# A change to a kernel

A Trainium2 kernel in raw Bass. Each change is traced through the code before it is run; then its result is given, and at the end why.

## The inputs

From the reference program:

~~~python
kernel_name = 'mk_decoder_preln_d2_seqx_r4_6d35db'
~~~

The reference program's inputs, by name, type and shape:

~~~text
x: float32 [16, 256, 256]
ctx_1024: float32 [16, 77, 256]
mask_BxS2_bk1: bool [16, 77]
mask_SxS2_bk1: bool [256, 77]
L0_attn_w_qkv: float32 [256, 768]
L0_attn_b_qkv: float32 [768]
L0_attn_w_out: float32 [256, 256]
L0_attn_b_out: float32 [256]
L0_xattn_Wq: float32 [256, 256]
L0_xattn_bq: float32 [256]
L0_xattn_Wk: float32 [256, 256]
L0_xattn_bk: float32 [256]
L0_xattn_Wv: float32 [256, 256]
L0_xattn_bv: float32 [256]
L0_xattn_Wo: float32 [256, 256]
L0_xattn_bo: float32 [256]
L0_ffn_w1: float32 [8, 256, 512]
L0_ffn_b1: float32 [8, 512]
L0_ffn_w2: float32 [8, 512, 512]
L0_ffn_b2: float32 [8, 512]
L0_ffn_w3: float32 [8, 512, 256]
L0_ffn_b3: float32 [8, 256]
L0_ffn_gate_w: float32 [256, 8]
L0_ffn_gate_b: float32 [8]
L1_attn_Wq: float32 [256, 256]
L1_attn_Wk: float32 [256, 256]
L1_attn_Wv: float32 [256, 256]
L1_attn_Wo: float32 [256, 256]
L1_xattn_Wq: float32 [256, 256]
L1_xattn_bq: float32 [256]
L1_xattn_Wk: float32 [256, 256]
L1_xattn_bk: float32 [256]
L1_xattn_Wv: float32 [256, 256]
L1_xattn_bv: float32 [256]
L1_xattn_Wo: float32 [256, 256]
L1_xattn_bo: float32 [256]
L1_ffn_w_gate: float32 [768, 256]
L1_ffn_w_up: float32 [768, 256]
L1_ffn_w_down: float32 [256, 768]
~~~

## The kernel

This version passes the check below. Parts that the changes do not touch are left out, as marked.

~~~python
import concourse.bass as bass
from concourse import mybir
from contextlib import ExitStack, contextmanager
F32 = mybir.dt.float32
F32R = mybir.dt.float32r
BF16 = mybir.dt.bfloat16
I16 = mybir.dt.int16
U16 = mybir.dt.uint16
U8 = mybir.dt.uint8
I32 = mybir.dt.int32
U32 = mybir.dt.uint32
ALU = mybir.AluOpType
ACT = mybir.ActivationFunctionType
AX = mybir.AxisListType
B, S, D = 16, 256, 256
S2 = 77
S2P = S2 + 1
H = 16
HD = D // H
P = 128
KC = D // P
ST = S // P
TILES = B * ST
EPS = 1e-5
MASKED = -float(2 ** 100)
# ... lines 26 to 40 left out
def inverse_deviation(nc, pool, ln, par, chain, n, done):
    nc.gpsimd.tensor_tensor(ln["var_eps"][par][:], ln["mv"][par][:, :, 1], ln["eps"][:], ALU.add).then_inc(chain, 1)
    pool.wait_ge(chain, n + 1)
    nc.gpsimd.tensor_tensor(ln["rstd"][par][:], ln["var_eps"][par][:], ln["half"][:], ALU.pow).then_inc(done, 1)
def gate(engine, passed):
    engine.sem_inc(passed, 1)
def layernorm_tiles(sb):
    ln = {n: [sb(f"{n}{i}", [P, ST] + rest, F32) for i in range(2)]
          for n, rest in (("stats", [6]), ("mv", [2]), ("var_eps", []), ("rstd", []))}
    ln |= {n: sb(n, [P, ST], F32) for n in ("eps", "half")}
    return ln
def statistics(nc, dve, ln, par, rows, bn, passed, stat, b):
    for s in range(ST):
        op = nc.vector.bn_stats(ln["stats"][par][:, s, :], rows(b, s))
    op.then_inc(bn, 1)
    dve.wait_ge(bn, b + 1)
    gate(dve, passed)
    for s in range(ST):
        op = nc.vector.bn_aggr(ln["mv"][par][:, s, :], ln["stats"][par][:, s, :])
    op.then_inc(stat, 1)
def normalise(nc, ln, par, rows, out, normed, b):
    for s in range(ST):
        op = nc.vector.tensor_scalar(out[:, s, :], rows(b, s), ln["mv"][par][:, s, 0:1],
                                     ln["rstd"][par][:, s:s + 1], ALU.subtract, ALU.mult)
    op.then_inc(normed, 1)
GROUP = {"window": 1, "causal": 1, "cross_pad": 2, "cross_mask": 2}
# ... lines 67 to 72 stand in the diff
        self.cross = kind in ("cross_pad", "cross_mask")
        self.biased = w["bq"] is not None
        self.nk = S2 if self.cross else S
        self.nkc = S2P if self.cross else S
        self.ktiles = 1 if self.cross else ST
        self.krows = S2 if self.cross else P
        self.pairs = GROUP[kind]
        self.groups = PAIRS_H // self.pairs
        if kind == "window":
            w1 = P + R
            self.direct = [(0, 0, w1, 0), (1, S - w1, w1, w1)]
            self.shifted = [(0, 0, w1, 0), (1, S - w1, w1, w1)]
        elif kind == "causal":
            self.direct = [(1, 0, S, 0), (0, 0, P, S)]
            self.shifted = [(1, P, P, 0), (0, 0, S, P)]
        else:
            self.direct = [(0, 0, S2P, 0), (1, 0, S2P, S2P)]
            self.shifted = [(0, 0, S, 0)]
        self.width1 = sum(n for _, _, n, _ in self.direct)
        self.width2 = sum(n for _, _, n, _ in self.shifted)
R = 32
def attention(nc, layers_in, x_sb, q_pair, k_pair, v_aug, ident, selects, eye):
    NL = len(layers_in)
    N = NL * B
    STEPS = N + 3
    tag = layers_in[0].kind
    with ExitStack() as ctx:
        def sb(name, shape, dt):
            return ctx.enter_context(nc.sbuf_tensor(f"{tag}_{name}", shape, dt))
        def pb(name, shape):
            return ctx.enter_context(nc.psum_tensor(f"{tag}_{name}", shape, F32))
        sem = ctx.enter_context(semaphores(nc, tag))
        prob = sb("prob", [P, 2, 2, 2, S + P], F32)
        ln = layernorm_tiles(sb)
        xn = [sb(f"xn{i}", [P, ST, D], F32) for i in range(2)]
        xT = sb("xT", [P, KC, S], F32)
# ... lines 109 to 114 stand in the diff
        o_aug = sb("o_aug", [P, 4, S], F32)
        recip = sb("recip", [P, ST * H], F32)
        o_tok = sb("o_tok", [P, ST, H, HD], F32)
        oT = sb("oT", [P, KC, S], F32)
        ones_row = sb("ones_row", [1, P], F32)
        bv_wide = sb("bv_wide", [P, KC, P], F32)
        for L in layers_in:
            k = L.kind
            L.wq, L.wk, L.wv, L.wo = (sb(f"{k}_{n}", [P, KC, D], F32) for n in ("wq", "wk", "wv", "wo"))
            L.bq, L.bk, L.bv = (sb(f"{k}_{n}", [P, KC], F32) for n in ("bq", "bk", "bv"))
            L.bo = sb(f"{k}_bo", [1, D], F32)
            L.out_bias = sb(f"{k}_out_bias", [P, D], F32)
            if L.cross:
# ... lines 128 to 147 stand in the diff
                L.padT_u8 = sb("padT_u8", [S2, B], U8)
                L.pad_rows = sb("pad_rows", [P, B, S2P], F32R)
                L.padT = sb("padT", [S2, B], F32)
                L.pad_now = [sb(f"pad_now{i}", [P, S2P], F32R) for i in range(2)]
        ps1 = pb("ps1", [P, 2, 512])
        ps2 = pb("ps2", [P, 2, 512])
        pso = pb("pso", [P, 2, 512])
        misc = pb("misc", [P, 2, 512])
        loaded = sem("loaded")
        consts = sem("consts")
        scaled = sem("scaled")
        halved = sem("halved")
# ... lines 160 to 165 left out
        dve_passed = sem("dve_passed")
# ... lines 167 to 190 left out
        m_lo = sem("m_lo")
        m_mm = sem("m_mm")
        m_ev = sem("m_ev")
        s2_mm = sem("s2_mm")
        expd = sem("expd")
        pv_mm = sem("pv_mm")
        o_ev = sem("o_ev")
        o_mm = sem("o_mm")
        recip_done = sem("recip_done")
        o_norm = sem("o_norm")
        oT_mm = sem("oT_mm")
        oT_ev = sem("oT_ev")
# ... lines 203 to 209 stand in the diff
        xT_ps = bank(0).rearrange("p (k t) -> p k t", k=KC)
        q_ps = bank(1).rearrange("p (k t) -> p k t", k=KC)
        o_heads = misc[:, :, :].rearrange("p s (h d) -> p (s h) d", d=VW)
        rows_of = (slice(0, 64), slice(64, 128))
        STACK_DMAS = 8
        def k_ps(L):
            return bank(0)[:, 0:KC * L.nk].rearrange("p (k t) -> p k t", k=KC)
        def v_ps(L):
            return bank(1)[:, 0:L.ktiles * D].rearrange("p (k h d) -> p (k h) d", k=L.ktiles, d=HD)
        def steps(engine, step):
            for r in range(NL):
                if r == 0:
# ... lines 222 to 230 left out
        def layer_at(ref, lag=0):
            return layers_in[(ref - lag) // B]
        def before(t, ref, lag):
            r = (ref - lag) // B
            return sum(L.groups for L in layers_in[0:r]) * B + (t - lag - r * B) * layers_in[r].groups
# ... lines 236 to 249 left out
        with nc.Block() as block:
            @block.sync
            def _(sp):
# ... lines 253 to 258 left out
                for L in layers_in:
# ... lines 260 to 265 left out
                                sp.dma_start(tile[:], w[name].rearrange("(k p) -> p k", p=P)).then_inc(loaded, 16)
                        sp.dma_start(L.bo[:], w["bo"].rearrange("(o n) -> o n", o=1)).then_inc(loaded, 16)
                    if L.kind == "cross_mask":
                        sp.dma_start(L.mask_u8[:], L.masks.rearrange("(s p) k -> p s k", p=P)).then_inc(loaded, 16)
                        with nc.allow_non_contiguous_dma(reason="a small mask, transposed"):
                            sp.dma_start(L.maskT_u8[:], L.masks.rearrange("q k -> k q")).then_inc(loaded, 16)
                    if L.kind == "cross_pad":
                        flat = L.masks.rearrange("b k -> (b k)").rearrange("(o n) -> o n", o=1)
                        for row in (0, 64):
                            sp.dma_start(L.pad_u8[row:row + 1].rearrange("p b k -> p (b k)"), flat).then_inc(loaded, 16)
                        with nc.allow_non_contiguous_dma(reason="a small mask, transposed"):
                            sp.dma_start(L.padT_u8[:], L.masks.rearrange("b k -> k b")).then_inc(loaded, 16)
                if n_half:
# ... lines 279 to 291 stand in the diff
                        return
                    nk = layer_at(ref).nk
                    for hf in range(2):
                        if hf == 0:
                            sp.wait_ge(q_lo, t + 1)
                            sp.wait_ge(q_hi, t + 1)
                        if active(ref, 2):
                            C = layer_at(ref, 2)
                            sp.wait_ge(s2_mm, before(t, ref, 2) + C.groups // 2 * (hf + 1))
                        elif active(ref, 1):
                            sp.wait_ge(s1_mm, layer_at(ref, 1).groups // 2 * hf + 1)
                        pairs = slice(4 * hf, 4 * hf + 4)
                        for n in range(4):
                            rows = slice(n, n + 4 * 31 + 1, 4)
                            sp.dma_start(q_pair[par][rows, pairs, :].bitcast(F32),
                                         q_parts[par][:, n % 2, hf, :].bitcast(F32)).then_inc(stacked[hf], 16)
                        if hf == 0:
                            sp.wait_ge(k_lo, t + 1)
                            sp.wait_ge(k_hi, t + 1)
                        for n in range(4):
                            rows = slice(n, n + 4 * 31 + 1, 4)
                            sp.dma_start(k_pair[par][rows, pairs, 0:nk].bitcast(F32),
                                         k_parts[par][:, n // 2, hf, 0:nk].bitcast(F32)).then_inc(stacked[hf], 16)
                steps(sp, step)
            @block.gpsimd
            def _(pool):
                nc.gpsimd.memset(ones_row[:], 1.0)
                nc.gpsimd.memset(m_cols[:].bitcast(F32), 0.0)
                nc.gpsimd.memset(m_rows[:].bitcast(F32), 0.0)
                for L in layers_in:
# ... lines 322 to 328 stand in the diff
                        nc.gpsimd.memset(L.pad_rows[:].bitcast(F32), 0.0)
                nc.gpsimd.memset(ln["eps"][:], EPS)
                nc.gpsimd.memset(ln["half"][:], -0.5).then_inc(pool_chain, 1)
                pool.wait_ge(pool_chain, 1)
                selected = 0
                for L in layers_in:
                    if L.kind == "window":
                        w1 = P + R
                        for first, off in ((0, 0), (w1, R)):
                            m = L.mask_nat[0][:, first:first + w1]
                            nc.gpsimd.affine_select(out=m, in_=m, compare_op=ALU.is_ge, fill=MASKED,
                                                    base=R - off, pattern=[[1, w1]], channel_multiplier=-1)\
                              .then_inc(pool_chain, 1)
                            selected += 1
                            pool.wait_ge(pool_chain, 1 + selected)
                            nc.gpsimd.affine_select(out=m, in_=m, compare_op=ALU.is_ge, fill=MASKED,
                                                    base=R + off, pattern=[[-1, w1]], channel_multiplier=1)\
                              .then_inc(pool_chain, 1)
# ... lines 347 to 354 stand in the diff
                pool.sem_inc(consts, 1)
                def layernorm(t, ref):
                    pool.wait_ge(stat, t + 1)
                    inverse_deviation(nc, pool, ln, ref % 2, pool_chain, 1 + selected + t, scaled_by)
                def add_bias(t, ref):
                    pool.wait_ge(normed, t + 1)
                    pool.wait_ge(bias_done, len(with_bias))
                    gate(pool, pool_passed)
                    L = layer_at(ref)
                    row = in_x(t, ref)
                    for s in range(ST):
                        op = nc.gpsimd.tensor_tensor(row(t, s), row(t, s), L.out_bias[:], ALU.add)
                    op.then_inc(biased, 1)
                def step(t, ref):
                    par = ref % 2
                    if active(ref, 0):
                        L = layer_at(ref)
                        if L.cross:
                            if ref >= 2:
                                pool.wait_ge(v_mm, t - 1)
                                gate(pool, pool_passed)
# ... lines 376 to 381 left out
                    if active(ref, 0) and layer_at(ref).kind == "cross_pad":
# ... lines 383 to 385 left out
                        gate(pool, pool_passed)
                        nc.gpsimd.tensor_copy(L.pad_now[par][:], L.pad_rows[:, bass.ds(item(t, ref), 1), :].squeeze(1))\
                          .then_inc(pad_ready, 1)
                    if active(ref, 0):
# ... lines 390 to 392 left out
                        gate(pool, pool_passed)
# ... lines 394 to 401 left out
            def _(dve):
                n = 0
                for L in crosses:
                    for t in range(CTX_TILES):
# ... lines 406 to 408 left out
                        nc.vector.tensor_copy(L.ctxT[:, :, t * P:t * P + cols],
                                              ps1[:, t % 2, 0:KC * P].rearrange("p (k t) -> p k t", k=KC)[:, :, 0:cols])\
# ... lines 411 to 413 left out
                for L in layers_in:
# ... lines 415 to 417 left out
                    if L.kind == "cross_mask":
                        nc.vector.tensor_scalar(L.mask_nat[0][:].rearrange("p (s k) -> p s k", s=ST)[:, :, 0:S2],
                                                L.mask_u8[:], -1.0, -MASKED, ALU.add, ALU.mult)
                        nc.vector.tensor_scalar(L.mask_nat[1][0:S2, :], L.maskT_u8[:], -1.0, -MASKED, ALU.add, ALU.mult)
                    if L.kind == "cross_pad":
                        for row in (0, 64):
                            nc.vector.tensor_scalar(L.pad_rows[row:row + 1, :, 0:S2], L.pad_u8[row:row + 1],
                                                    -1.0, -MASKED, ALU.add, ALU.mult)
                        nc.vector.tensor_scalar(L.padT[:], L.padT_u8[:], -1.0, -MASKED, ALU.add, ALU.mult)
                nc.vector.memset(recip[:], 0.0).then_inc(scaled, 1)
                dve.wait_ge(scaled, 1)
                for n, L in enumerate(with_bias):
                    if n:
                        dve.wait_ge(bias_mm, n)
                    nc.vector.tensor_copy(bv_wide[:], L.bv[:].unsqueeze(2).to_broadcast([P, KC, P])).then_inc(scaled, 1)
                    dve.wait_ge(bias_mm, n + 1)
                    nc.vector.tensor_copy(L.out_bias[:], bank(n)[:, 0:D]).then_inc(bias_done, 1)
                def low_part(parts, psum, bias, high, done, t, nk):
                    dve.wait_ge(high, t + 1)
                    for k in range(KC):
                        op = nc.vector.scalar_tensor_tensor(parts[:, 1, k, 0:nk], psum[:, k, :], bias[:, k:k + 1],
                                                            parts[:, 0, k, 0:nk].bitcast(F32), ALU.add, ALU.subtract)
                    op.then_inc(done, 1)
                def split_max(t, ref, lag, hf):
                    i = t - lag
                    n = i * 2 + hf
                    L = layer_at(ref, lag)
                    dve.wait_ge(s1_max, before(t, ref, lag) + L.groups // 2 * (hf + 1))
                    if ref - lag >= 1:
                        dve.wait_ge(m_mm, n - 1)
                    cols = m_cols[:, hf].rearrange("p s c -> p c s")
                    for ab in range(2):
                        op = nc.vector.tensor_copy(cols[:, 64 * ab:64 * ab + 4, :], m_tok[:, hf, ab])
                    op.then_inc(m_hi, 1)
                    dve.wait_ge(m_hi, n + 1)
                    for ab in range(2):
                        op = nc.vector.tensor_tensor(cols[:, 64 * ab + 4:64 * ab + 8, :], m_tok[:, hf, ab],
                                                     cols[:, 64 * ab:64 * ab + 4, :].bitcast(F32), ALU.subtract)
                    op.then_inc(m_lo, 1)
                def row_max(t, ref, i):
                    L = layer_at(ref, 1)
                    if i % L.pairs:
# ... lines 460 to 471 stand in the diff
                            ps1[:, :, 0:2 * L.width1].rearrange("p a (j k) -> p a j k", j=2 * ST)[:, :, :, 0:S2], AX.X)
                    op.then_inc(s1_max, 1)
                def add_output(t, ref, lag):
                    d = t - lag
                    dve.wait_ge(proj_mm, d + 1)
                    if layer_at(ref, lag).biased:
                        dve.wait_ge(biased, biased_upto(d, ref - lag))
                    x = x_at(d, ref - lag)
                    nc.vector.tensor_tensor(x, x, bank(1).rearrange("p (s n) -> p s n", s=ST), ALU.add).then_inc(added, 1)
                def biased_upto(d, dref):
                    r = dref // B
                    return d + 1 - B * sum(not L.biased for L in layers_in[0:r])
                def stats(t, ref):
                    if ref >= B:
                        dve.wait_ge(added, t - B + 1)
                    statistics(nc, dve, ln, ref % 2, in_x(t, ref), bn, dve_passed, stat, t)
                def step(t, ref):
# ... lines 489 to 491 left out
                    for i in range(PAIRS_H):
                        if i == 6 and active(ref, 3):
                            dve.wait_ge(o_mm, t - 2)
                            nc.vector.reciprocal(recip[:].unsqueeze(2), o_heads[:, :, HD:HD + 1]).then_inc(recip_done, 1)
                            dve.wait_ge(recip_done, t - 2)
                            nc.vector.tensor_tensor(o_tok[:].rearrange("p s h d -> p (s h) d"), o_heads[:, :, 0:HD],
                                                    recip[:].unsqueeze(2).to_broadcast([P, ST * H, HD]), ALU.mult)\
# ... lines 499 to 507 left out
                        if i == 3 and active(ref, 0):
                            L = layer_at(ref)
                            low_part(k_parts[par], k_ps(L), L.bk, k_hi, k_lo, t, L.nk)
# ... lines 511 to 529 left out
            def _(act):
                def high_part(parts, psum, bias, mm, done, t, nk):
                    act.wait_ge(mm, t + 1)
                    for k in range(KC):
                        op = nc.scalar.activation(parts[:, 0, k, 0:nk], psum[:, k, :], ACT.Identity, bias=bias[:, k:k + 1])
                    op.then_inc(done, 1)
                def max_rows(t, lag, hf):
                    act.wait_ge(m_mm, (t - lag) * 2 + hf + 1)
                    nc.scalar.activation(m_rows[0:MAXW, hf, :], bank(0)[0:MAXW, 0:S], ACT.Copy).then_inc(m_ev, 1)
                def exponentials(t, ref, i):
                    L = layer_at(ref, 2)
                    if i % L.pairs:
# ... lines 542 to 544 left out
                    act.wait_ge(s2_mm, before(t, ref, 2) + i // L.pairs + 1)
                    if i % 2 == 0 and not (ref - 2 == 0 and qd < 2):
                        act.wait_ge(pv_mm, c * NQ + qd - 1)
                    if L.cross:
# ... lines 549 to 553 left out
                    if L.kind == "cross_pad":
                        gate(act, act_passed)
# ... lines 556 to 561 left out
                def step(t, ref):
                    par = ref % 2
                    for i in range(PAIRS_H):
# ... lines 565 to 582 left out
                        if i == 1 and active(ref, 0):
                            L = layer_at(ref)
                            if active(ref, 2):
                                for hf in range(2):
                                    act.wait_ge(stacked[hf], (t - 1) * 16 * STACK_DMAS)
                            high_part(q_parts[par], q_ps, L.bq, q_mm, q_hi, t, S)
                        if i == 2 and active(ref, 0):
                            L = layer_at(ref)
                            high_part(k_parts[par], k_ps(L), L.bk, k_mm, k_hi, t, L.nk)
                steps(act, step)
            @block.tensor
            def _(pe):
                n = 0
                for L in crosses:
                    if n == 0:
                        pe.wait_ge(ctx_loaded, 32 * len(crosses))
                    for t in range(CTX_TILES):
# ... lines 600 to 602 left out
                        for k in range(KC):
                            op = nc.tensor.transpose(ps1[:, t % 2, k * P:k * P + cols],
# ... lines 605 to 614 left out
                        nc.tensor.matmul(bank(n)[:, 0:D], bv_wide[:, k, :], L.wo[:, k, :], start=(k == 0), stop=False)
                    nc.tensor.matmul(bank(n)[:, 0:D], ones_row[:], L.bo[:], start=False, stop=True).then_inc(bias_mm, 1)
                if with_bias:
                    pe.wait_ge(bias_done, len(with_bias))
                if n_half:
                    pe.wait_ge(halved, 16 * n_half)
                def scores(t, ref, i):
                    L = layer_at(ref, 1)
                    if i % L.pairs:
                        return
                    par = (ref - 1) % 2
                    if i % 4 == 0:
# ... lines 627 to 644 stand in the diff
                        for ab in range(2):
                            rows = L.pad_now[par][rows_of[ab], :].unsqueeze(1).to_broadcast([64, L.pairs * ST, S2P])
                            nc.tensor.matmul(ps1[:, ab, 0:L.pairs * L.width1].rearrange("p (j k) -> p j k", k=S2P),
                                             selects[rows_of[ab], 4, :], rows, start=True, stop=False,
                                             skip_group_check=True)
                        fresh = False
                    for j in range(L.pairs):
                        for qt, k0, nk, col in L.direct:
                            for ab in range(2):
                                op = nc.tensor.matmul(ps1[:, ab, j * L.width1 + col:j * L.width1 + col + nk],
                                                      q_pair[par][rows_of[ab], i + j, qt * P:qt * P + P],
                                                      k_pair[par][rows_of[ab], i + j, k0:k0 + nk],
                                                      start=fresh, stop=True, skip_group_check=True)
                    op.then_inc(s1_mm, 1)
                def shifted(t, ref, i):
                    L = layer_at(ref, 2)
                    if i % L.pairs:
                        return
                    par, hf, kr = ref % 2, i // 4, L.krows
                    if i % 4 == 0:
                        pe.wait_ge(m_ev, (t - 2) * 2 + hf + 1)
                    wait(pe, expd, before(t, ref, 2) + i // L.pairs)
                    fresh = True
                    if L.mask_key is not None:
                        for half in range(2):
                            for ab in range(2):
                                if L.cross:
                                    dst = ps2[0:kr, ab, 0:2 * S].rearrange("p (j t) -> p j t", j=2)
                                    m = L.mask_key[rows_of[ab], half, :].unsqueeze(1).to_broadcast([64, 2, S])
                                else:
                                    m = L.mask_key[rows_of[ab], half, :]
                                    dst = ps2[0:kr, ab, L.mask_at[1]:L.mask_at[1] + m.shape[1]]
                                nc.tensor.matmul(dst, eye[rows_of[ab], half, 0:kr], m, start=(half == 0), stop=False,
                                                 skip_group_check=True)
                        fresh = False
                    for j in range(L.pairs):
                        for n, (kt, q0, nq, col) in enumerate(L.shifted):
                            for ab in range(2):
                                nc.tensor.matmul(ps2[0:kr, ab, j * L.width2 + col:j * L.width2 + col + nq],
                                                 selects[rows_of[ab], i % 4 + j, 0:kr], m_rows[rows_of[ab], hf, q0:q0 + nq],
                                                 start=(fresh and j == 0 and n == 0), stop=False, skip_group_check=True)
                    for j in range(L.pairs):
                        for kt, q0, nq, col in L.shifted:
                            for ab in range(2):
                                op = nc.tensor.matmul(ps2[0:kr, ab, j * L.width2 + col:j * L.width2 + col + nq],
                                                      k_pair[par][rows_of[ab], i + j, kt * P:kt * P + kr],
                                                      q_pair[par][rows_of[ab], i + j, q0:q0 + nq],
                                                      start=False, stop=True, skip_group_check=True)
                    op.then_inc(s2_mm, 1)
                def pv(t, ref, lag, qd):
                    L = layer_at(ref, lag)
                    c, par, kr = t - lag, (ref - lag) % 2, L.krows
                    pe.wait_ge(expd, before(t, ref, lag) + (qd + 1) * (2 // L.pairs))
# ... lines 698 to 702 left out
                    for m, (kt, q0, nq, col) in enumerate(order):
                        for j in range(4):
                            dst = pso[32 * j:32 * j + 32, qd // 2, (qd % 2) * S:(qd % 2) * S + S]
                            op = nc.tensor.matmul(dst[:, q0:q0 + nq], v_aug[par][0:kr, kt, 4 * qd + j, :],
                                                  prob[0:kr, qd % 2, j // 2, j % 2, col:col + nq],
                                                  start=(m == 0), stop=(m == len(order) - 1), skip_group_check=True)
                    op.then_inc(pv_mm, 1)
                def max_out(t, lag, hf):
                    pe.wait_ge(m_lo, (t - lag) * 2 + hf + 1)
                    for s in range(ST):
                        op = nc.tensor.transpose(bank(0)[0:MAXW, s * P:s * P + P], m_cols[:, hf, s, :].bitcast(F32), ident[:])
                    op.then_inc(m_mm, 1)
                def step(t, ref):
                    par = ref % 2
                    L = layer_at(ref) if active(ref, 0) else None
                    for i in range(PAIRS_H):
# ... lines 719 to 738 left out
                        if i == 4 and active(ref, 0):
                            pe.wait_ge(q_lo, t + 1)
                            for s in range(L.ktiles):
                                for k in range(KC):
                                    lhs = L.ctx_b[par][:, k, :] if L.cross else xT[:, k, s * P:s * P + P]
# ... lines 744 to 756 left out
                        if i == 2 and active(ref, 0):
                            wait(pe, m_ev, upto(t, ref, 2, 2))
                            if L.cross:
                                pe.wait_ge(ctx_ready, ctx_upto(t, ref))
                            for f in range(KC):
                                for k in range(KC):
                                    rhs = L.ctx_b[par][:, k, :] if L.cross else xT[:, k, :]
# ... lines 764 to 800 left out
                def ctx_upto(t, ref):
                    r = ref // B
                    return t + 1 - B * sum(not L.cross for L in layers_in[0:r])
# ... lines 804 to 819 left out
def experts(nc, a, x_sb, ident, slots_dram, y_dram):
    with ExitStack() as ctx:
        def sb(name, shape, dt):
            return ctx.enter_context(nc.sbuf_tensor(f"moe_{name}", shape, dt))
# ... lines 824 to 827 left out
        with ExitStack() as inner:
            def isb(name, shape, dt):
                return inner.enter_context(nc.sbuf_tensor(f"moe_{name}", shape, dt))
# ... lines 831 to 834 left out
            before = isb("before", [P, P], F32)
# ... lines 836 to 862 left out
            kept, factors, dve_passed = sem("kept"), sem("factors"), sem("dve_passed")
            row_of = lambda b, s: x_sb[:, bass.ds(b * ST + s, 1), :].squeeze(1)
            with nc.Block() as block:
                @block.sync
                def _(sp):
                    with nc.allow_non_contiguous_dma(reason="eight columns"):
                        sp.dma_start(gw[:], a["L0_ffn_gate_w"].rearrange("(k p) e -> p k e", p=P)).then_inc(loaded, 16)
                        sp.dma_start(gb[:], a["L0_ffn_gate_b"].rearrange("(o e) -> o e", o=1).to_broadcast([P, NE]))\
# ... lines 871 to 876 left out
                def _(pool):
                    nc.gpsimd.memset(zeros[:], 0.0).then_inc(zeroed, 1)
                    nc.gpsimd.memset(ln["eps"][:], EPS)
                    nc.gpsimd.memset(ln["half"][:], -0.5)
                    nc.gpsimd.memset(ones[:], 1.0)
                    nc.gpsimd.iota(iota_e[:], pattern=[[1, NE]], base=0, channel_multiplier=0,
                                   allow_small_or_imprecise_dtypes=True)
                    nc.gpsimd.iota(iota_t[:], pattern=[[1, MT]], base=0, channel_multiplier=0,
# ... lines 885 to 887 left out
                    nc.gpsimd.affine_select(out=before[:], in_=before[:], compare_op=ALU.is_gt, fill=0.0, base=0,
                                            pattern=[[1, P]], channel_multiplier=-1).then_inc(consts, 1)
# ... lines 890 to 948 left out
                def _(dve):
                    def rows_normed(b, par, more):
                        if more:
                            statistics(nc, dve, ln, 1 - par, row_of, bn, dve_passed, stat, b + 1)
# ... lines 953 to 957 left out
                    statistics(nc, dve, ln, 0, row_of, bn, dve_passed, stat, 0)
# ... lines 959 to 970 left out
                    wide = lambda m: m[:].unsqueeze(2).to_broadcast([P, TILES, NE])
# ... lines 972 to 974 left out
                    link(nc.vector.tensor_tensor(g[:], logit_ps[:, 0:TILES * NE].rearrange("p (t e) -> p t e", e=NE),
                                                 gb[:].unsqueeze(1).to_broadcast([P, TILES, NE]), ALU.add))
                    link(nc.vector.reduce_max(red[:], g[:], AX.X))
# ... lines 978 to 980 left out
                    link(nc.vector.reduce_sum(red[:], g[:], AX.X))
# ... lines 982 to 990 left out
                    for k in range(2):
                        op = nc.vector.tensor_tensor(hot[:, k], iota_e[:].unsqueeze(1).to_broadcast([P, TILES, NE]),
                                                     best_f[:, :, k:k + 1].to_broadcast([P, TILES, NE]), ALU.is_equal)
                    link(op)
                    nc.vector.tensor_tensor(both[:], hot[:, 0], hot[:, 1], ALU.add).then_inc(hot_done, 1)
# ... lines 996 to 998 left out
                    for e in range(NE):
                        op = nc.vector.tensor_tensor_scan(upto_t[:, :, e], ones[:, 0:TILES], total[:, :, e], 0.0,
                                                          ALU.mult, ALU.add)
                    link(op)
                    link(nc.vector.tensor_scalar(n_tiles[:], upto_t[:, TILES - 1, :], 1.0 / TM, (TM - 1) / 2.0 / TM,
                                                 ALU.mult, ALU.add))
                    link(nc.vector.tensor_scalar(n_tiles[:], n_tiles[:], ROUND, -ROUND, ALU.add, ALU.add))
                    link(nc.vector.tensor_tensor_scan(end_tile[:], ones[:, 0:NE], n_tiles[:], 0.0, ALU.mult, ALU.add))
                    link(nc.vector.tensor_tensor(start_tile[:], end_tile[:], n_tiles[:], ALU.subtract))
                    link(nc.vector.tensor_tensor(slot[:], upto_t[:], total[:], ALU.subtract))
                    link(nc.vector.tensor_tensor(slot[:], slot[:], in_bank(0), ALU.add))
                    link(nc.vector.scalar_tensor_tensor(slot[:], start_tile[:].unsqueeze(1).to_broadcast([P, TILES, NE]),
                                                        float(TM), slot[:], ALU.mult, ALU.add))
# ... lines 1012 to 1014 left out
                    for k in range(2):
                        op = nc.vector.reduce_sum(pos_f[:, :, k], hot[:, k], AX.X)
                    link(op)
                    nc.vector.tensor_copy(pos[:], pos_f[:]).then_inc(placed, 1)
                    link(nc.vector.tensor_scalar(te[:], iota_t[:], start_tile[:, 1:2], None, ALU.is_ge))
                    for e in range(2, NE):
                        link(nc.vector.scalar_tensor_tensor(te[:], iota_t[:], start_tile[:, e:e + 1], te[:],
                                                            ALU.is_ge, ALU.add))
                    nc.vector.tensor_copy(tile_expert[:], te[:])
        with ExitStack() as inner:
            def isb(name, shape, dt):
                return inner.enter_context(nc.sbuf_tensor(f"moe_{name}", shape, dt))
            def ipb(name, banks):
                return inner.enter_context(nc.psum_tensor(f"moe_{name}", [P, banks, 512], F32))
# ... lines 1029 to 1058 left out
            with nc.Block() as block:
# ... lines 1060 to 1137 left out
                def _(dve):
# ... lines 1139 to 1141 left out
                    def tile(j, r, uses):
# ... lines 1143 to 1150 left out
                        nc.vector.tensor_tensor(y[r][:], y_ps[:, r, :].rearrange("p (s d) -> p s d", s=TS),
                                                b3.unsqueeze(1).to_broadcast([P, TS, D]), ALU.add).then_inc(y_done, 1)
                    tiles(dve, tile)
        with ExitStack() as inner:
# ... lines 1155 to 1158 left out
            with nc.Block() as block:
# ... lines 1160 to 1169 left out
                def _(dve):
                    for n in range(2 * TILES):
# ... lines 1172 to 1175 left out
                        nc.vector.scalar_tensor_tensor(x_sb[:, t, :], got[n % SLOTS][:], gate2[:, t, k:k + 1],
                                                       x_sb[:, t, :], ALU.mult, ALU.add).then_inc(summed, 1)
# ... lines 1178 to 1186 left out
def quantised_ffn(nc, a, ident, x_dram, out_dram):
    with ExitStack() as ctx:
        def sb(name, shape, dt):
            return ctx.enter_context(nc.sbuf_tensor(f"ffn_{name}", shape, dt))
# ... lines 1191 to 1203 left out
        with ExitStack() as inner:
            def isb(name, shape, dt):
                return inner.enter_context(nc.sbuf_tensor(f"ffn_{name}", shape, dt))
# ... lines 1207 to 1219 left out
            x_in, factors, dve_passed = sem("x_in"), sem("factors"), sem("dve_passed")
# ... lines 1221 to 1229 left out
            with nc.Block() as block:
# ... lines 1231 to 1243 left out
                def _(pool):
                    nc.gpsimd.memset(ln["eps"][:], EPS)
                    nc.gpsimd.memset(ln["half"][:], -0.5).then_inc(chain, 1)
# ... lines 1247 to 1285 left out
                def _(dve):
# ... lines 1287 to 1293 left out
                    wide = lambda m: m[:].unsqueeze(2).to_broadcast([P, 3 * NB, QBLOCK])
                    link(nc.vector.tensor_reduce(wmax[:], blocks, AX.X, ALU.max, apply_absolute_value=True))
# ... lines 1296 to 1298 left out
                    link(nc.vector.tensor_scalar(blocks, blocks, ROUND, -ROUND, ALU.add, ALU.add))
# ... lines 1300 to 1302 left out
                    def rows_normed(b, par, more):
                        if more:
                            statistics(nc, dve, ln, 1 - par, row_of, bn, dve_passed, stat, b + 1)
# ... lines 1306 to 1309 left out
                    statistics(nc, dve, ln, 0, row_of, bn, dve_passed, stat, 0)
# ... lines 1311 to 1318 left out
                    for c in range(NCH):
                        op = nc.vector.tensor_reduce(peak[:, c:c + 1], xT[:, :, c * CH:(c + 1) * CH], AX.XY, ALU.max,
                                                     apply_absolute_value=True)
                    op.then_inc(peaked, 1)
        def scale_steps(dve, link, found, reduced, at, n_peaks, unit):
            nc.vector.reduce_max(top[:], peak[:, 0:n_peaks], AX.X).then_inc(found, 1)
# ... lines 1325 to 1362 left out
        with ExitStack() as stage, nc.Block() as block:
# ... lines 1364 to 1369 left out
            def _(dve):
                link = linker(dve, chain, [0])
                scale_steps(dve, link, found, reduced, X_, NCH, 1.0)
                link(nc.vector.tensor_scalar(xT[:], xT[:], inverse[:, X_:X_ + 1], ROUND, ALU.mult, ALU.add))
                nc.vector.tensor_scalar(xT[:], xT[:], -ROUND, QMAX, ALU.add, ALU.min).then_inc(xq, 1)
                with dve.Fori(0, NCH) as c:
                    for g in range(GROUPS):
                        dve.wait_ge(ev, c * IB + (PAIR * (g + 1) + BANKS))
                        nc.vector.tensor_reduce(peak[:, bass.ds(c * GROUPS + g, 1)],
                                                wide_f[:, PAIR * g:PAIR * g + PAIR, bass.ds(c * CH, CH)],
                                                AX.XY, ALU.max, apply_absolute_value=True)
# ... lines 1381 to 1391 left out
        with ExitStack() as stage, nc.Block() as block:
# ... lines 1393 to 1399 left out
            def _(dve):
# ... lines 1401 to 1407 left out
                with dve.Fori(0, NCH // 2) as turn:
                    for i in range(2 * GROUPS):
# ... lines 1410 to 1417 left out
                        nc.vector.tensor_reduce(peak[:, bass.ds(n, 1)], sig[i % 2][:], AX.XY, ALU.max,
                                                apply_absolute_value=True).then_inc(used, 1)
                        dve.wait_ge(ev, turn * (2 * IB) + (PAIR * (i + 1) + BANKS))
                        nc.vector.tensor_reduce(peak[:, bass.ds(n + NG, 1)], wide_f[:, fs, cols], AX.XY, ALU.max,
# ... lines 1422 to 1447 left out
        with ExitStack() as stage, nc.Block() as block:
# ... lines 1449 to 1459 left out
            def _(dve):
                link = linker(dve, chain, [0])
                nc.vector.reduce_max(top2[:], peak[:, NG:2 * NG], AX.X).then_inc(found2, 1)
# ... lines 1463 to 1469 left out
                with dve.Fori(0, NCH // 2) as turn:
                    for i in range(2 * GROUPS):
# ... lines 1472 to 1486 left out
                        nc.vector.tensor_reduce(peak[:, bass.ds(n, 1)], wide_f[:, fs, cols], AX.XY, ALU.max,
# ... lines 1488 to 1505 left out
        def piece(*shape):
            n = 1
            for d in shape:
# ... lines 1509 to 1511 left out
            return v.rearrange("p (a b) -> p a b", b=shape[-1])
# ... lines 1513 to 1515 left out
        with ExitStack() as stage, nc.Block() as block:
# ... lines 1517 to 1533 left out
            def _(dve):
# ... lines 1535 to 1538 left out
                def quantise(b, par):
                    cols = bass.ds(b * S, S)
                    nc.vector.tensor_scalar(wide_f[:, :, cols], wide_f[:, :, cols], inverse[:, PROD:PROD + 1], ROUND,
                                            ALU.mult, ALU.add).then_inc(rounded, 1)
# ... lines 1543 to 1545 left out
                    nc.vector.tensor_scalar(prod_q[par], wide_f[:, :, cols], -ROUND, QMAX, ALU.add, ALU.min)\
                      .then_inc(quant, 1)
                def finish(b, par):
# ... lines 1549 to 1552 left out
                    nc.vector.scalar_tensor_tensor(y_rows[par], prod_ps[:, par, :].rearrange("p (s d) -> p s d", s=ST),
                                                   scales[:, PROD:PROD + 1], x_rows[par], ALU.mult, ALU.add)\
# ... lines 1555 to 1590 left out
def program(nc, a, out):
    with ExitStack() as top:
        ident = top.enter_context(nc.sbuf_tensor("ident", [P, P], F32))
        setup = top.enter_context(nc.semaphore("setup"))
# ... lines 1595 to 1597 left out
        with nc.Block() as block:
            @block.gpsimd
            def _(pool):
                nc.gpsimd.memset(ident[:], 0.0).then_inc(setup, 1)
                pool.wait_ge(setup, 1)
                nc.gpsimd.affine_select(out=ident[:], in_=ident[:], compare_op=ALU.not_equal, fill=1.0, base=0,
                                        pattern=[[-1, P]], channel_multiplier=1).then_inc(setup, 1)
        layers(nc, a, ident, x_flat, x_dram)
        quantised_ffn(nc, a, ident, x_dram, out_flat)
def layers(nc, a, ident, x_flat, x_dram):
    with ExitStack() as ctx:
# ... lines 1609 to 1615 left out
        eye = ctx.enter_context(nc.sbuf_tensor("eye", [P, 2, P], BF16))
# ... lines 1617 to 1621 left out
        with nc.Block() as block:
# ... lines 1623 to 1629 left out
            def _(pool):
# ... lines 1631 to 1633 left out
                nc.gpsimd.memset(eye[:], 0.0).then_inc(filled, 1)
# ... lines 1635 to 1639 left out
            def _(dve):
# ... lines 1641 to 1643 left out
                for half in range(2):
                    for part in (slice(0, 64), slice(64, 128)):
                        nc.vector.tensor_copy(eye[part, half, 64 * half:64 * half + 64], ident[part, part])
                nc.vector.tensor_tensor(picked[:, 0:4], ident[:, 0:4], ident[:, 4:8], ALU.add)
                nc.vector.tensor_tensor(picked2[:], ident[:, 64:68], ident[:, 68:72], ALU.add)
                nc.vector.tensor_tensor(picked[:, 4:5], ident[:, 0:1], ident[:, 64:65], ALU.add).then_inc(turned, 1)
                dve.wait_ge(turned, 1)
                nc.vector.tensor_tensor(picked[:, 0:4], picked[:, 0:4], picked2[:], ALU.add).then_inc(turned, 1)
                dve.wait_ge(turned, 2)
                nc.vector.tensor_scalar(selects[:, 0:4, :], picked[:, 0:4].unsqueeze(2).to_broadcast([P, 4, P]),
                                        -1.0, None, ALU.mult)
                nc.vector.tensor_copy(selects[:, 4, :], picked[:, 4:5].to_broadcast([P, P])).then_inc(turned, 1)
        names = {"wq": "Wq", "wk": "Wk", "wv": "Wv", "wo": "Wo", "bq": "bq", "bk": "bk", "bv": "bv", "bo": "bo"}
        def layer(kind):
            if kind == "window":
# ... lines 1659 to 1662 left out
                return Layer(kind, w, None, None)
            of, mask = {"cross_pad": ("L0_xattn", "mask_BxS2_bk1"), "causal": ("L1_attn", None),
                        "cross_mask": ("L1_xattn", "mask_SxS2_bk1")}[kind]
            w = {k: a.get(f"{of}_{n}") for k, n in names.items()}
            return Layer(kind, w, a["ctx_1024"].rearrange("b s d -> (b s) d") if mask else None, a[mask] if mask else None)
        def attend(*kinds):
            attention(nc, [layer(k) for k in kinds], x_sb, q_pair, k_pair, v_aug, ident, selects, eye)
        slots_dram = nc.dram_tensor("moe_slots_dram", [MT * TM, D], F32).ap()
        y_dram = nc.dram_tensor("moe_y_dram", [MT * TM, D], F32).ap()
        attend("window", "cross_pad")
        experts(nc, a, x_sb, ident, slots_dram, y_dram)
        attend("causal", "cross_mask")
# ... lines 1675 to 1681 left out
def score_order(w):
    lead = w.shape[:-1]
    return w.reshape(*lead, KC, 2, 4, HD).swapaxes(-1, -2).reshape(*lead, D)
def value_order(w):
    tail = w.shape[1:]
    return w.reshape(2, 2, 2, 2, HD, *tail).swapaxes(1, 2).reshape(D, *tail)
def pack(inputs):
    import numpy as np
    a = {n: np.asarray(v) for n, v in inputs.items()}
    rows = lambda w: w.reshape(NE, w.shape[1] // P, P, w.shape[2]).transpose(0, 2, 1, 3).reshape(NE, P, -1)
# ... lines 1692 to 1698 left out
    for i, order in enumerate((score_order, score_order, lambda w: value_order(w.T).T)):
        part = slice(i * D, i * D + D)
        qkv[:, part] = order(qkv[:, part])
        qkv_bias[part] = (score_order if i < 2 else value_order)(qkv_bias[part])
# ... lines 1703 to 1713 left out
def kernel(**inputs):
# ... lines 1715 to 1719 left out
    arguments = {n: nc.dram_tensor(f"{n}_in", v.shape, mybir.dt.from_np(v.dtype), kind="ExternalInput").ap()
                 for n, v in arrays.items()}
    out = nc.dram_tensor("x_out", _SHAPE, F32, kind="ExternalOutput").ap()
# ... lines 1723 to 1725 left out
~~~

## The check

Each version is built for the chip and then run in the instruction-level simulator with its race detector on. The run must end, and the outputs must be finite and agree with the reference within bounds. A version can fail by a data race, a semaphore race, a deadlock, NaN or inf, wrong values, a read of memory that it has not written, or a refusal by the build. The simulator fills memory that was never written with NaN and refuses most reads of bytes that still belong to an earlier tile. The race detector takes semaphore waits and drains, with what follows from them, as order. Queue order serves between TensorE's matmuls and transposes, except in the row-tile case below; on another engine it does not order a compute instruction's write after an earlier compute instruction's read, whatever the distance. It also counts as data races, when nothing orders them, two engines on one PSUM bank and 32-partition quadrant, reads included; two matmuls from different row tiles of one tiling mode into one bank and quadrant; and two Pool instructions in which different Q7 cores both read or both write the same 16 partitions, the cores being counted from each operand's start partition. A wait on an engine's compute instruction covers its earlier compute instructions. Most reads of SBUF or PSUM bytes last written under another tensor's name are refused, padding included.

## Change 1, to the kernel above

~~~diff
--- before.py
+++ after.py
@@ -67,6 +67,7 @@
 PAIRS_H = H // 2
 NQ = H // 4
 MAXW = 72
+LEAST_SCORE = -3.0e38
 class Layer:
     def __init__(self, kind, w, context, masks):
         self.kind, self.w, self.context, self.masks = kind, w, context, masks
@@ -109,6 +110,7 @@
         q_parts = [sb(f"q_parts{i}", [P, 2, KC, S], F32R) for i in range(2)]
         k_parts = [sb(f"k_parts{i}", [P, 2, KC, S], F32R) for i in range(2)]
         v_stage = sb("v_stage", [P, ST * H, HD], F32)
+        masked = sb("masked", [P, 8, S], BF16)
         m_tok = sb("m_tok", [P, 2, 2, 4, ST], F32)
         m_cols = sb("m_cols", [P, 2, ST, MAXW], F32R)
         m_rows = sb("m_rows", [P, 2, S], F32R)
@@ -128,20 +130,19 @@
                 L.ctx_b = [sb(f"{k}_ctx_b{i}", [P, KC, S2], F32) for i in range(2)]
                 L.ctx_rows = sb(f"{k}_ctx_rows", [P, CTX_TILES, D], F32)
                 L.ctxT = sb(f"{k}_ctxT", [P, KC, B * S2], F32)
-            L.mask_tok = L.mask_key = None
+            L.mask_key = None
             if k == "window":
                 L.mask_nat = [sb("window_mask", [P, 2 * (P + R)], BF16)]
-                L.mask_tok = L.mask_key = sb("window_mask_half", [P, 2, 2 * (P + R)], BF16)
+                L.mask_key = sb("window_mask_half", [P, 2, 2 * (P + R)], BF16)
                 L.mask_at = (0, 0)
             elif k == "causal":
-                L.mask_nat = [sb(f"causal_mask{i}", [P, 2 * P], BF16) for i in range(2)]
-                L.mask_tok, L.mask_key = (sb(f"causal_mask_half{i}", [P, 2, 2 * P], BF16) for i in range(2))
+                L.mask_nat = [sb(f"causal_mask{i}", [P, 3 * P], BF16) for i in range(2)]
+                L.mask_key = sb("causal_mask_half", [P, 2, 2 * P], BF16)
                 L.mask_at = (P, 0)
             elif k == "cross_mask":
                 L.mask_u8 = sb("mask_u8", [P, ST, S2], U8)
                 L.maskT_u8 = sb("maskT_u8", [S2, S], U8)
                 L.mask_nat = [sb("cross_mask1", [P, ST * S2P], BF16), sb("cross_mask2", [P, S], BF16)]
-                L.mask_tok = sb("cross_mask1_half", [P, 2, ST * S2P], BF16)
                 L.mask_key = sb("cross_mask2_half", [P, 2, S], BF16)
             else:
                 L.pad_u8 = sb("pad_u8", [P, B, S2], U8)
@@ -203,7 +204,7 @@
         proj_mm = sem("proj_mm")
         added = sem("added")
         n_load = sum(4 + (4 if L.biased else 0) + {"cross_mask": 2, "cross_pad": 3}.get(L.kind, 0) for L in layers_in)
-        n_half = sum({"window": 4, "causal": 8, "cross_mask": 8}.get(L.kind, 0) for L in layers_in)
+        n_half = sum({"window": 4, "causal": 4, "cross_mask": 4}.get(L.kind, 0) for L in layers_in)
         crosses = [L for L in layers_in if L.cross]
         with_bias = [L for L in layers_in if L.biased]
         bank = lambda k: misc[:, k, :]
@@ -279,13 +280,12 @@
                     sp.wait_ge(consts, 1)
                     sp.wait_ge(scaled, 1)
                 for L in layers_in:
-                    if L.mask_tok is None:
+                    if L.mask_key is None:
                         continue
-                    halves = [L.mask_tok] if L.kind == "window" else [L.mask_tok, L.mask_key]
-                    for nat, out in zip(L.mask_nat, halves):
-                        for part in rows_of:
-                            for half in range(2):
-                                sp.dma_start(out[part, half, :], nat[rows_of[half], :]).then_inc(halved, 16)
+                    nat = L.mask_nat[-1][:, P:3 * P] if L.kind == "causal" else L.mask_nat[-1][:]
+                    for part in rows_of:
+                        for half in range(2):
+                            sp.dma_start(L.mask_key[part, half, :], nat[rows_of[half], :]).then_inc(halved, 16)
                 def step(t, ref):
                     par = ref % 2
                     if not active(ref, 0):
@@ -322,7 +322,7 @@
                     if not L.biased:
                         nc.gpsimd.memset(L.bq[:], 0.0)
                         nc.gpsimd.memset(L.bk[:], 0.0)
-                    if L.mask_tok is not None:
+                    if L.mask_key is not None:
                         for m in L.mask_nat:
                             nc.gpsimd.memset(m[:], 0.0)
                     if L.kind == "cross_pad":
@@ -347,8 +347,8 @@
                             selected += 1
                     if L.kind == "causal":
                         for m, sign in zip(L.mask_nat, (1, -1)):
-                            nc.gpsimd.affine_select(out=m[:], in_=m[:], compare_op=ALU.is_ge, fill=MASKED, base=0,
-                                                    pattern=[[0, 2], [-sign, P]], channel_multiplier=sign)\
+                            nc.gpsimd.affine_select(out=m[:, P:3 * P], in_=m[:, P:3 * P], compare_op=ALU.is_ge, fill=MASKED,
+                                                    base=0, pattern=[[0, 2], [-sign, P]], channel_multiplier=sign)\
                               .then_inc(pool_chain, 1)
                             selected += 1
                 pool.wait_ge(pool_chain, 1 + selected)
@@ -460,12 +460,18 @@
                         return
                     hf, j = i // 4, i % 4
                     dve.wait_ge(s1_mm, before(t, ref, 1) + i // L.pairs + 1)
-                    if L.kind == "causal":
-                        nc.vector.reduce_max(m_tok[:, hf, :, j, 1], ps1[:, :, 0:S], AX.X)
-                        op = nc.vector.reduce_max(m_tok[:, hf, :, j, 0], ps1[:, :, S:S + P], AX.X)
-                    elif L.kind == "window":
-                        op = nc.vector.reduce_max(m_tok[:, hf, :, j, :],
-                                                  ps1[:, :, 0:L.width1].rearrange("p a (s k) -> p a s k", s=ST), AX.X)
+                    if L.mask_key is not None:
+                        gate(dve, dve_passed)
+                        junk = 0
+                        for p in range(L.pairs):
+                            for qt, _, nk, col in L.direct:
+                                for ab in range(2):
+                                    nk_real = min(nk, L.nk)
+                                    op = nc.vector.tensor_tensor_reduce(
+                                        masked[:, junk, 0:nk_real], ps1[:, ab, p * L.width1 + col:p * L.width1 + col + nk_real],
+                                        L.mask_nat[0][:, col:col + nk_real], 1.0, LEAST_SCORE, ALU.add, ALU.max,
+                                        m_tok[:, hf, ab, j + p, qt:qt + 1])
+                                    junk += 1
                     else:
                         op = nc.vector.reduce_max(
                             m_tok[:, hf, :, j:j + 2, :].rearrange("p a j s -> p a (j s)"),
@@ -627,18 +633,6 @@
                         pe.wait_ge(stacked[i // 4], t * 16 * STACK_DMAS)
                     wait(pe, s1_max, before(t, ref, 1) + i // L.pairs)
                     fresh = True
-                    if L.mask_tok is not None:
-                        for half in range(2):
-                            for ab in range(2):
-                                if L.cross:
-                                    dst = ps1[:, ab, 0:L.pairs * L.width1].rearrange("p (j k) -> p j k", j=L.pairs)
-                                    m = L.mask_tok[rows_of[ab], half, :].unsqueeze(1).to_broadcast([64, L.pairs, L.width1])
-                                else:
-                                    m = L.mask_tok[rows_of[ab], half, :]
-                                    dst = ps1[:, ab, L.mask_at[0]:L.mask_at[0] + m.shape[1]]
-                                nc.tensor.matmul(dst, eye[rows_of[ab], half, :], m, start=(half == 0), stop=False,
-                                                 skip_group_check=True)
-                        fresh = False
                     if L.kind == "cross_pad":
                         if i == 0:
                             pe.wait_ge(pad_ready, item(t - 1, ref - 1) + 1)
~~~

### Trace

1. Hunks in diff order.
 - New constant `LEAST_SCORE = -3.0e38`.
 - New SBUF tensor `masked` [P, 8, S] BF16.
 - `mask_tok` disappears. `mask_key` is kept. Causal `mask_nat` grows from 2P to 3P columns.
 - `n_half` becomes 4 per masked layer kind.
 - The sync DMAs fill `mask_key` only, from `mask_nat[-1]`, sliced P:3P for causal.
 - The memset guard now tests `mask_key`.
 - Causal `affine_select` now works on columns P:3P.
 - `row_max` uses `tensor_tensor_reduce` over `ps1` and `mask_nat[0]`, writing `masked` and `m_tok`, with `gate(dve, dve_passed)`.
 - `scores` loses the mask matmuls into `ps1`, so `fresh` stays True outside cross_pad.

2. Semaphore `halved`. Each masked layer now issues 2 parts x 2 halves = 4 DMAs of 16. Window plus cross_pad gives n_half = 4, so the wait is for 64; cross_pad keeps `mask_key` None and is skipped by `continue`. Causal plus cross_mask gives 8 DMAs, 128, and `pe.wait_ge(halved, 16 * n_half)` asks for 128. The full count is met and all transfers are awaited, so completion order does not matter.

3. Causal mask contents. The memset zeroes all 384 columns of both tensors. Pool waits for `pool_chain` 1 and then selects on [P, 256] with pattern [[0,2],[-sign,P]], two triangular blocks as before, at columns 128..255 and 256..383. `direct` is (qt 1, k 0..255, col 0) and (qt 0, k 0..127, col 256). For qt 1, keys 0..127 get zero and keys 128..255 the triangle; qt 0 gets the triangle at 256..383. The removed matmuls put the 2P mask at `mask_at[0]` = P of `ps1`, which is the same columns. `mask_key` takes `mask_nat[1][:, 128:384]`, the two blocks it held earlier. `selected` still rises by 2.

4. Window and cross_mask contents. The window mask has 320 columns, with direct columns 0..159 and 160..319, and `mask_nat[-1]` is the same single tensor for the DMA. In cross_mask, `nk_real = min(78, 77)` = 77, so columns 0..76 and 78..154 are read. DVE writes exactly these through `rearrange(...)[:, :, 0:S2]`. In `ps1`, p = 1 starts at 156 and its last read column is 156 + 78 + 76 = 310, inside 512. Every byte has a writer.

5. Who orders DVE's reads of `mask_nat[0]` after Pool's memset and selects? Any DVE wait on `consts` is in left-out lines. A printed chain exists, though. Pool waits for `pool_chain` 1 + selected, then increments `consts`. SP waits for `consts` and `scaled` and starts the halving DMAs. PE waits for `halved` before any scores. DVE waits for `s1_mm` before row_max. `n_half` is nonzero in both attention calls, so that chain always applies. DVE's own cross_mask writes precede `scaled`, which DVE awaits. The concurrent accesses by SP's DMAs are reads.

6. Scratch `masked`. Window and causal use 1 x 2 x 2 = 4 slots, and cross_mask 2 x 2 x 2 = 8, indices 0..7, which fits. Widths are 160, 256, 128 and 77, at most S. Within a call every slot is distinct. Does the next call overwrite slot 0 unordered? `scores` at i waits for `s1_max` at before + i // pairs, meaning every earlier row_max is complete, and DVE then waits for `s1_mm` of this group. For i = 1 the chain is s1_max 1, scores 1, s1_mm 2, slot 0 again. For i = 7 it is s1_max 7, then s1_mm 8. At the next step's i = 0 the value covers all 8. The write-after-write is ordered by semaphores.

7. `ps1` against PE. `op.then_inc(s1_max, 1)` sits on the last of 4 or 8 reductions, and a wait on it covers the earlier ones. PE cannot write `ps1` for the next group until then, and DVE cannot read before `s1_mm`. No bank of `ps1` is touched by both engines at once.

8. `m_tok`. Indices `[:, hf, ab, j + p, qt]` reach j + p = 2 + 1 = 3, and qt is 0 or 1. These are the elements the old reductions wrote, now one [P,1] each. `split_max` waits for `s1_max` up to the half's last group before reading. Could the next step's write overtake its reads? Those reads are followed by `m_lo`, which `max_out` on PE awaits; the placement of max_out against scores is in left-out lines, but the rewrite happens at the same DVE point behind the same waits as the replaced reduction.

9. PSUM bits. `fresh` True makes each score matmul start=True, stop=True. Causal bank ab receives columns 0..255 and then 256..383. The second start clears the whole bank's bits, but the Trainium skill's PSUM page says that only bits are cleared, not data. No region takes a second contribution, so nothing needs the bits afterwards. cross_pad still sets `fresh = False` after its own mask matmul. Row tile ab still writes bank ab alone, so the two row tiles never share a bank.

10. Operand rules. in0 is fp32 PSUM and in1 is BF16 SBUF, one PSUM input, both from partition 0. The output is in SBUF, so the narrow PSUM write rule is not involved. The accumulator is F32 and its operation is max, not a low-precision sum. The argument order (scale 1.0, initial LEAST_SCORE, add, max, accumulator) is consistent, though the builder's signature is not printed; this remains a residual risk. `gate` adds increments to `dve_passed`, from DVE only, with no printed wait on it.

11. Values. `m_tok` feeds only the row shift in `m_rows`, added to `ps2` before exp, with masks still applied there through `mask_key`. score + mask equals what PSUM accumulation gave; a masked entry becomes about -2^100, above LEAST_SCORE, finite, and representable in BF16. A rounding of the maximum would be one shift shared by all keys of a query, which the division by the sum cancels.

12. Space. `masked` adds 4096 bytes per partition. The second call nets 4096 + 512 - 1024 - 624 = 2960. The total cannot be formed from printed lines, and growth is small.

13. Weighing. The riskiest new accesses are DVE's reads of Pool-written masks, closed by consts to halved to s1_mm, and reuse of `masked`, closed by `wait(pe, s1_max, ...)`. Only the instruction form remains uncertain. The forecast is that the version passes.

Verdict before the run: it passes the check (chance of passing: 85 in 100).

### Result

The version passed the check. It also gave the right result on a Trainium2 chip.

## Why change 1 passed

A near version failed with a data race:

~~~text
RaceCondition: Single-core race (core 0)
WRITE(window_masked) without proper synchronization with prior op WRITE(window_masked) which is DVE instruction #52, but this WRITE is only synchronized with DVE instructions through #48.
[cut]
~~~

From that version to this one:

~~~diff
--- before.py
+++ after.py
@@ -111,5 +111,5 @@
         k_parts = [sb(f"k_parts{i}", [P, 2, KC, S], F32R) for i in range(2)]
         v_stage = sb("v_stage", [P, ST * H, HD], F32)
-        masked = sb("masked", [P, S], F32)
+        masked = sb("masked", [P, 8, S], BF16)
         m_tok = sb("m_tok", [P, 2, 2, 4, ST], F32)
         m_cols = sb("m_cols", [P, 2, ST, MAXW], F32R)
@@ -462,4 +462,6 @@
                     dve.wait_ge(s1_mm, before(t, ref, 1) + i // L.pairs + 1)
                     if L.mask_key is not None:
+                        gate(dve, dve_passed)
+                        junk = 0
                         for p in range(L.pairs):
                             for qt, _, nk, col in L.direct:
@@ -467,7 +469,8 @@
                                     nk_real = min(nk, L.nk)
                                     op = nc.vector.tensor_tensor_reduce(
-                                        masked[:, 0:nk_real], ps1[:, ab, p * L.width1 + col:p * L.width1 + col + nk_real],
+                                        masked[:, junk, 0:nk_real], ps1[:, ab, p * L.width1 + col:p * L.width1 + col + nk_real],
                                         L.mask_nat[0][:, col:col + nk_real], 1.0, LEAST_SCORE, ALU.add, ALU.max,
                                         m_tok[:, hf, ab, j + p, qt:qt + 1])
+                                    junk += 1
                     else:
                         op = nc.vector.reduce_max(
~~~

The easiest break is `masked`, which every `tensor_tensor_reduce` must write although only `m_tok` is used. No wait stands between the reductions of one `row_max` call. The index `junk` gives each its own slot: 1 x 2 x 2 = 4 for window or causal, 2 x 2 x 2 = 8 for cross_mask, which `[P, 8, S]` holds.

The next call reuses slot 0. PE first passes `wait(pe, s1_max, before(t, ref, 1) + i // L.pairs)`, and DVE then passes its `s1_mm` wait. `s1_max` sits on the last reduction, and a wait on it covers the earlier ones.

The near version wrote `masked[:, 0:nk_real]` every time. Its message has a WRITE of `window_masked` after DVE instruction #52, synchronised only through #48. Likely #52 is an earlier reduction of the same call and #48 lies in work already covered by the semaphores; the message does not name the second instruction. The added `gate` stands before the loop, so it cannot separate two reductions inside it; the slots do. The deciding rule, from the message and the code, is that two DVE writes of the same bytes need a semaphore chain or an explicit drain between them. No chip run of the near version is shown. The diff also changes `masked` from F32 to BF16, which does not bear on the order of the writes.

The trace in hindsight. The forecast was right. Step 6 decided it: 4 or 8 distinct slots within a call, and `s1_max` to `s1_mm` between calls. Step 8 leaned on left-out lines and on "the same waits as the replaced reduction", so its `m_tok` reuse was not traced to a closing line. Step 10 left the argument order of `tensor_tensor_reduce` open; the build and the correct output settle that doubt. Step 12 could not form the space total; the build settles it. The pass agrees with step 5's chain from `consts` through `halved` to `s1_mm`, but does not single it out, since left-out lines may hold a further DVE wait.

To carry over. When a reduction is replaced by a DVE instruction that also writes a throwaway full-width output, check that output for write after write: count the instructions between two semaphore waits against the distinct slots, then find the chain that orders reuse of the first slot.
